# A change to a kernel

A Trainium2 kernel in Tile. Each change is traced through the code before it is run; then its result is given, and at the end why.

## The inputs

The reference program's inputs, by name, type and shape:

~~~text
x: float32 [2, 128, 64, 64]
L0_conv_embed_w: float32 [128, 128]
L0_conv_embed_b: float32 [128]
L0_conv_outc_w: float32 [128, 128]
L0_conv_outc_b: float32 [128]
L0_conv_ln_g: float32 [2, 128]
L0_conv_ln_b: float32 [2, 128]
L0_conv_in_w: float32 [2, 512, 128]
L0_conv_conv_w: float32 [2, 256, 1, 4]
L0_conv_conv_b: float32 [2, 256]
L0_conv_xproj_w: float32 [2, 40, 256]
L0_conv_dtproj_w: float32 [2, 256, 8]
L0_conv_dtproj_b: float32 [2, 256]
L0_conv_A_log: float32 [2, 256, 16]
L0_conv_ssm_D: float32 [2, 256]
L0_conv_mout_w: float32 [2, 128, 256]
L0_conv_ffn_w1: float32 [2, 512, 128]
L0_conv_ffn_b1: float32 [2, 512]
L0_conv_ffn_w2: float32 [2, 128, 512]
L0_conv_ffn_b2: float32 [2, 128]
L1_conv_Wq: float32 [128, 128, 3, 3]
L1_conv_bq: float32 [128]
L1_conv_Wk: float32 [128, 128, 3, 3]
L1_conv_bk: float32 [128]
L1_conv_Wv: float32 [128, 128, 3, 3]
L1_conv_bv: float32 [128]
L1_conv_Wo: float32 [128, 128, 1, 1]
L1_conv_bo: float32 [128]
L2_conv_wq: float32 [128, 128]
L2_conv_bq: float32 [128]
L2_conv_wk: float32 [128, 128]
L2_conv_bk: float32 [128]
L2_conv_wv: float32 [128, 128]
L2_conv_bv: float32 [128]
L2_conv_gamma: float32 [1]
L3_conv_conv_w: float32 [4, 128, 128, 3, 3]
L3_conv_conv_b: float32 [4, 128]
L3_conv_attn_in_w: float32 [384, 128]
L3_conv_attn_in_b: float32 [384]
L3_conv_attn_out_w: float32 [128, 128]
L3_conv_attn_out_b: float32 [128]
L3_conv_ln_g: float32 [128]
L3_conv_ln_b: float32 [128]
L3_conv_fus_w: float32 [128, 512]
L3_conv_fus_b: float32 [128]
~~~

## The kernel

This version passes the check below. Parts that the changes do not touch are left out, as marked.

~~~python
from contextlib import ExitStack
import concourse.bass as bass
from concourse import mybir
from concourse._compat import with_exitstack
F32 = mybir.dt.float32
AF = mybir.ActivationFunctionType
ALU = mybir.AluOpType
AX = mybir.AxisListType
PSUM = bass.MemoryType.PSUM
ACT = mybir.EngineType.Activation
B, C, H, W = 2, 128, 64, 64
N = H * W
P = 128
CH = 512
NCH = N // CH
RPC = CH // W
NL = 2
DS = 16
DI = 2 * C
NJ = DI // P
R = (C + 15) // 16
NX = R + 2 * DS
KC = 4
NH = 8
HD = C // NH
SCALES = (1, 2, 4, 8)
NS = len(SCALES)
LN_EPS = 1e-5
EXP_LN_SET = "natural_log_exp_and_others"
K_ID, K_CM, K_HS, K_VS, K_ONE = 0, 128, 256, 512, 528
NK = 656
_VEC = [("embed_b", 1), ("outc_b", 1)]
# ... lines 33 to 41 left out
VEC, NV = {}, 0
# ... lines 43 to 45 left out
WL_IN, WL_XP, WL_MO, WL_W1, WL_W2 = 0, 512, 592, 848, 1360
NWL = 1872
WS_O, WS_Q, WS_K, WS_V, WS_IN, WS_OUT, WS_FUS = 0, 128, 256, 384, 512, 896, 1024
NWS = 1536
@with_exitstack
def tile_conv_seq(ctx: ExitStack, tc, x, consts, vecs, wemb, wlay, wconv, wdt, wqkv, wsmall, wms, out):
    nc = tc.nc
    kp = ctx.enter_context(tc.tile_pool(name="const", bufs=1))
    kc = kp.tile([P, NK], F32, name="kc")
    vec = kp.tile([P, NV], F32, name="vec")
    we = kp.tile([P, 2, C], F32, name="we")
    ws = kp.tile([P, NWS], F32, name="ws")
    xt = kp.tile([P, B, H + 2, W + 2], F32, name="xt")
    nc.sync.dma_start(kc, consts)
    nc.sync.dma_start(vec, vecs)
    nc.sync.dma_start(we, wemb)
    def xv(b, c):
        return xt[:, b, 1 + c * RPC : 1 + (c + 1) * RPC, 1 : W + 1]
    def rows(ap):
        return ap.rearrange("p (h w) -> p h w", w=W)
    for b in range(B):
# ... lines 67 to 73 left out
    cm = kc[:, K_CM : K_CM + P]
    ones = kc[:, K_ONE : K_ONE + P]
    def v1(name, i=0):
        return vec[:, VEC[name] + i : VEC[name] + i + 1]
    def pick(row, k, m=P):
        return ident[:k, row : row + 1].to_broadcast([k, m])
    def layer_norm(n, src, centred, dst, g, beta, sp, mm, mmtag, stat, stattag):
        var = stat.tile([8, CH], F32, name="var", tag=stattag)
        for i in range(n):
            pc = mm.tile([P, CH], F32, name="pc", tag=mmtag)
            nc.tensor.matmul(pc, lhsT=cm, rhs=src(i), start=True, stop=True)
            nc.vector.tensor_copy(centred(i), pc)
            sq = sp.tile([P, CH], F32, name="sq", tag="sq", bufs=2)
            nc.scalar.activation(sq, pc, AF.Square)
            at = K_VS + 8 - i
            nc.tensor.matmul(var[:n], lhsT=kc[:, at : at + n], rhs=sq, start=(i == 0), stop=(i == n - 1))
        ve = sp.tile([8, CH], F32, name="ve", tag="ve", bufs=1)
        nc.vector.tensor_scalar(ve[:n], var[:n], LN_EPS, None, ALU.add)
        rs = sp.tile([8, CH], F32, name="rs", tag="rs", bufs=1)
        nc.scalar.activation(rs[:n], ve[:n], AF.Ln)
        nc.scalar.activation(rs[:n], rs[:n], AF.Exp, scale=-0.5)
        nt = sp.tile([8, CH], F32, name="nt", tag="sq", bufs=2)
        nc.vector.tensor_tensor(nt[:n], rs[:n], rs[:n], ALU.mult)
        nc.vector.tensor_tensor(nt[:n], nt[:n], ve[:n], ALU.mult)
        nc.vector.tensor_scalar(nt[:n], nt[:n], -0.5, 1.5, ALU.mult, ALU.add)
        nc.vector.tensor_tensor(rs[:n], rs[:n], nt[:n], ALU.mult)
        for i in range(n):
            pr = mm.tile([P, CH], F32, name="pr", tag=mmtag)
            nc.tensor.matmul(pr, lhsT=pick(i, n), rhs=rs[:n], start=True, stop=True)
            nc.vector.scalar_tensor_tensor(dst(i), centred(i), g, pr, ALU.mult, ALU.mult)
            nc.vector.tensor_scalar(dst(i), dst(i), beta, None, ALU.add)
    with ExitStack() as s, tc.manual_schedule(engines={ACT}):
        wp = s.enter_context(tc.tile_pool(name="l0w", bufs=1))
        sp = s.enter_context(tc.tile_pool(name="l0s", bufs=1))
        mm = s.enter_context(tc.tile_pool(name="l0mm", bufs=2, space=PSUM))
        bc = s.enter_context(tc.tile_pool(name="l0bc", bufs=2, space=PSUM))
        dap = s.enter_context(tc.tile_pool(name="l0da", bufs=3, space=PSUM))
        yp = s.enter_context(tc.tile_pool(name="l0y", bufs=1, space=PSUM))
        sel = wp.tile([P, 32], F32, name="sel")
        nc.vector.tensor_reduce(sel, ident.rearrange("p (q m) -> p m q", q=4), AX.X, ALU.add)
        fsel = wp.tile([P, 4, 4, 32], F32, name="fsel")
        for g in range(4):
            nc.vector.tensor_copy(fsel[:, g], ident[:, 32 * g : 32 * g + 32].unsqueeze(1).to_broadcast([P, 4, 32]))
        bsel = wp.tile([NX, 2 * DS, 32], F32, name="bsel")
        nc.vector.tensor_copy(bsel, ident[:NX, R:NX].unsqueeze(2).to_broadcast([NX, 2 * DS, 32]))
        def four(g):
            return fsel[:, g].rearrange("p q d -> p (q d)")
        def rep(at):
            return bsel[:, at : at + 4].rearrange("p q d -> p (q d)")
        nc.scalar.preload_act_table_set(EXP_LN_SET)
        wl, wu, wd, am = [], [], [], []
        for l in range(NL):
            w = wp.tile([P, NWL], F32, name=f"wl{l}")
            nc.sync.dma_start(w, wlay[l])
            cw = sp.tile([P, KC, DI], F32, name="cw", tag="h", bufs=6)
            nc.sync.dma_start(cw.rearrange("p k d -> p (k d)"), wconv[l : l + 1, :].to_broadcast([P, KC * DI]))
            d = wp.tile([R, DI], F32, name=f"wd{l}")
            nc.sync.dma_start(d, wdt[l])
            u = wp.tile([P, KC, DI], F32, name=f"wu{l}")
            for k in range(KC):
                nc.vector.tensor_tensor(u[:, k, :], w[:, WL_IN : WL_IN + DI], cw[:, k, :], ALU.mult)
            an = wp.tile([P, NJ * DS], F32, name=f"an{l}")
            nc.scalar.activation(an, vec[:, VEC[f"A_log{l}"] : VEC[f"A_log{l}"] + NJ * DS], AF.Exp)
            nc.vector.tensor_scalar(an, an, -1.0, None, ALU.mult)
            a = wp.tile([P, NJ, 4, 4], F32, name=f"am{l}")
            for g in range(4):
                pa = mm.tile([P, NJ, DS], F32, name="pa", tag="mm")
# ... lines 141 to 147 left out
        for b in range(B):
            def tv(c, b=b):
                return xv(b, c)
            for c in range(NCH):
                pe = mm.tile([P, CH], F32, name="pe", tag="mm")
                nc.tensor.matmul(pe, lhsT=we[:, 0, :], rhs=tv(c), start=True, stop=True)
                nc.scalar.activation(tv(c), rows(pe), AF.Identity, bias=v1("embed_b"))
            for l in range(NL):
                w, u_w, d_w, a_l = wl[l], wu[l], wd[l], am[l]
                g, beta = v1(f"ln_g{l}"), v1(f"ln_b{l}")
                xn = sp.tile([P, KC - 1 + N], F32, name="xn", tag="xn")
                nc.gpsimd.memset(xn[:, : KC - 1], 0.0)
                def xc(c, xn=xn):
                    return xn[:, KC - 1 + c * CH : KC - 1 + (c + 1) * CH]
                layer_norm(NCH, tv, xc, xc, g, beta, sp, bc, "bc", mm, "mm")
                carry = sp.tile([P, NJ, 4, 4], F32, name="carry", tag="carry", bufs=2)
                nc.gpsimd.memset(carry, 0.0)
                us, zs, dts, dtus, bcs = {}, {}, {}, {}, {}
                def project(c):
                    us[c] = sp.tile([P, NJ, CH], F32, name="u", tag="u", bufs=2)
                    zs[c] = sp.tile([P, NJ, CH], F32, name="z", tag="z", bufs=2)
                    for j in range(NJ):
                        pu = mm.tile([P, CH], F32, name="pu", tag="mm")
                        for k in range(KC):
                            nc.tensor.matmul(
                                pu, lhsT=u_w[:, k, j * P : (j + 1) * P], rhs=xn[:, c * CH + k : c * CH + k + CH],
                                start=(k == 0), stop=(k == KC - 1),
                            )
                        nc.scalar.activation(us[c][:, j, :], pu, AF.Silu, bias=v1(f"conv_b{l}", j))
                        pz = mm.tile([P, CH], F32, name="pz", tag="mm")
                        at = WL_IN + DI + j * P
                        nc.tensor.matmul(pz, lhsT=w[:, at : at + P], rhs=xc(c), start=True, stop=True)
                        nc.scalar.activation(zs[c][:, j, :], pz, AF.Silu)
                    nc.scalar.preload_act_table_set(EXP_LN_SET)
                def prepare(c):
                    pd = mm.tile([NX, CH], F32, name="pd", tag="mm")
                    for j in range(NJ):
                        at = WL_XP + j * NX
                        nc.tensor.matmul(pd, lhsT=w[:, at : at + NX], rhs=us[c][:, j, :], start=(j == 0), stop=(j == NJ - 1))
                    dbl = sp.tile([NX, CH], F32, name="dbl", tag="dbl", bufs=2)
                    nc.scalar.copy(dbl, pd)
                    bcs[c] = dbl
                    dt = dts[c] = sp.tile([P, NJ, CH], F32, name="dt", tag="dt", bufs=2)
                    dtu = dtus[c] = sp.tile([P, NJ, CH], F32, name="dtu", tag="dtu", bufs=2)
                    e = sp.tile([P, NJ, CH], F32, name="e", tag="e")
                    w1 = sp.tile([P, NJ, CH], F32, name="w1", tag="w1")
                    for j in range(NJ):
                        pt = mm.tile([P, CH], F32, name="pt", tag="mm")
                        nc.tensor.matmul(pt, lhsT=d_w[:, j * P : (j + 1) * P], rhs=dbl[:R], start=True, stop=True)
                        nc.scalar.activation(e[:, j, :], pt, AF.Abs, bias=v1(f"dt_b{l}", j))
                        nc.vector.tensor_scalar(dt[:, j, :], pt, v1(f"dt_b{l}", j), 0.0, ALU.add, ALU.max)
                    nc.scalar.activation(e, e, AF.Exp, scale=-1.0)
                    nc.vector.tensor_scalar(w1, e, 1.0, None, ALU.add)
                    nc.vector.scalar_tensor_tensor(e, w1, 1.0, e, ALU.subtract, ALU.subtract)
                    nc.vector.tensor_tensor(dt, dt, e, ALU.subtract)
                    nc.scalar.activation(w1, w1, AF.Ln)
                    nc.vector.tensor_tensor(dt, dt, w1, ALU.add)
                    nc.vector.tensor_tensor(dtu, dt, us[c], ALU.mult)
                def spread_bc(c):
                    dbl = bcs.pop(c)
                    for i, name in enumerate(("bb", "cb")):
                        o = sp.tile([P, 4, CH], F32, name=name, tag=name)
                        for m in range(4):
                            pb = mm.tile([P, CH], F32, name="pb", tag="mm")
                            nc.tensor.matmul(pb, lhsT=rep(i * DS + 4 * m), rhs=dbl, start=True, stop=True)
                            nc.scalar.copy(o[:, m, :], pb)
                        bcs[c, i] = o
                def scan(c, between):
                    dt, dtu, bb, cb = dts.pop(c), dtus.pop(c), bcs.pop((c, 0)), bcs.pop((c, 1))
                    u, z = us.pop(c), zs.pop(c)
                    for j in range(NJ):
                        py = yp.tile([P, CH], F32, name="py", tag="y")
                        hs = []
                        for g in range(4):
                            pdt = bc.tile([P, CH], F32, name="pdt", tag="bc")
                            nc.tensor.matmul(pdt, lhsT=four(g), rhs=dt[:, j, :], start=True, stop=True)
                            pdu = bc.tile([P, CH], F32, name="pdu", tag="bc")
                            nc.tensor.matmul(pdu, lhsT=four(g), rhs=dtu[:, j, :], start=True, stop=True)
                            h = sp.tile([P, 4, CH], F32, name="h", tag="h", bufs=6)
                            hs.append(h)
                            nc.vector.tensor_tensor(h, bb, pdu.unsqueeze(1).to_broadcast([P, 4, CH]), ALU.mult)
                            for m in range(4):
                                da = dap.tile([P, CH], F32, name="da", tag="da")
                                nc.scalar.activation(da, pdt, AF.Exp, scale=a_l[:, j, g, m : m + 1])
                                nc.vector.tensor_tensor_scan(h[:, m, :], da, h[:, m, :], carry[:, j, g, m : m + 1], ALU.mult, ALU.add)
                            nc.gpsimd.tensor_copy(carry[:, j, g, :].unsqueeze(2), h[:, :, CH - 1 : CH])
                            nc.gpsimd.tensor_tensor(h, h, cb, ALU.mult)
                            between(4 * j + g)
                        for m in range(4):
                            for g in range(4):
                                nc.tensor.matmul(
                                    py[32 * g : 32 * g + 32, :], lhsT=sel, rhs=hs[g][:, m, :], start=(m == 0), stop=(m == 3),
                                    tile_position=(0, 32 * g),
                                )
                        nc.vector.scalar_tensor_tensor(u[:, j, :], u[:, j, :], v1(f"ssm_D{l}", j), py, ALU.mult, ALU.add)
                    nc.gpsimd.tensor_tensor(z, z, u, ALU.mult)
                    po = mm.tile([P, CH], F32, name="po", tag="mm")
                    for j in range(NJ):
                        at = WL_MO + j * P
                        nc.tensor.matmul(po, lhsT=w[:, at : at + P], rhs=z[:, j, :], start=(j == 0), stop=(j == NJ - 1))
                    nc.vector.tensor_tensor(tv(c), tv(c), rows(po), ALU.add)
                project(0)
                prepare(0)
                spread_bc(0)
                for c in range(NCH):
                    def between(i, c=c):
                        if c + 1 < NCH and i == 2:
                            project(c + 1)
                        if c + 1 < NCH and i == 4:
                            prepare(c + 1)
                    scan(c, between)
                    if c + 1 < NCH:
                        spread_bc(c + 1)
                x2 = sp.tile([P, KC - 1 + N], F32, name="x2", tag="xn")
                def x2v(c, x2=x2):
                    return x2[:, KC - 1 + c * CH : KC - 1 + (c + 1) * CH]
                layer_norm(NCH, tv, x2v, x2v, g, beta, sp, bc, "bc", mm, "mm")
                for c in range(NCH):
                    hid = [sp.tile([P, 2, CH], F32, name=f"hid{i}", tag="uz"[i], bufs=2) for i in range(2)]
                    for f in range(4):
                        ph = dap.tile([P, CH], F32, name="ph", tag="da")
                        at = WL_W1 + f * P
                        nc.tensor.matmul(ph, lhsT=w[:, at : at + P], rhs=x2v(c), start=True, stop=True)
                        nc.scalar.activation(hid[f // 2][:, f % 2, :], ph, AF.Gelu, bias=v1(f"ffn_b1{l}", f))
                    pf = mm.tile([P, CH], F32, name="pf", tag="mm")
                    for f in range(4):
                        at = WL_W2 + f * P
                        nc.tensor.matmul(pf, lhsT=w[:, at : at + P], rhs=hid[f // 2][:, f % 2, :], start=(f == 0), stop=(f == 3))
                    nc.vector.scalar_tensor_tensor(tv(c), rows(pf), v1(f"ffn_b2{l}"), tv(c), ALU.add, ALU.add)
                nc.scalar.preload_act_table_set(EXP_LN_SET)
            for c in range(NCH):
                xr = sp.tile([P, CH], F32, name="xr", tag="e" if c % 2 else "w1")
                nc.sync.dma_start(xr, x[b, :, c * RPC : (c + 1) * RPC, :].rearrange("c h w -> c (h w)"))
                po = mm.tile([P, CH], F32, name="po2", tag="mm")
                nc.tensor.matmul(po, lhsT=we[:, 1, :], rhs=tv(c), start=True, stop=True)
                nc.vector.scalar_tensor_tensor(tv(c), rows(po), v1("outc_b"), rows(xr), ALU.add, ALU.add)
    wbig = ctx.enter_context(tc.tile_pool(name="wbig", bufs=1))
    wq = wbig.tile([P, 3, 9, C], F32, name="wq", tag="wbig")
    nc.sync.dma_start(wq, wqkv)
    nc.sync.dma_start(ws, wsmall)
    QG = 256
    with ExitStack() as s:
        sp = s.enter_context(tc.tile_pool(name="ats", bufs=1))
        pss = s.enter_context(tc.tile_pool(name="atps", bufs=2, space=PSUM))
        pst = s.enter_context(tc.tile_pool(name="atpt", bufs=2, space=PSUM))
        psa = s.enter_context(tc.tile_pool(name="atpa", bufs=1, space=PSUM))
        psm = s.enter_context(tc.tile_pool(name="atpm", bufs=1, space=PSUM))
        def attention(b, project, biases, scale, finish):
            q = sp.tile([P, N], F32, name="q", tag="q")
            k = sp.tile([P, N], F32, name="k", tag="k")
            vt = sp.tile([P, N // P, C], F32, name="vt", tag="vt")
            for which in (1, 2, 0):
                for c2 in range(NCH // 2):
                    pp = pss.tile([P, 2, CH], F32, name="pp", tag="s")
# ... lines 302 to 307 left out
                    vs = sp.tile([P, 2, CH], F32, name="vs", tag="vs", bufs=1)
                    nc.scalar.activation(vs, pp, AF.Identity, bias=biases[which])
                    for i in range(2):
                        pt = pst.tile([P, 4, P], F32, name="pvt", tag="t")
# ... lines 312 to 315 left out
            for grp in range(N // QG):
                pts = [sp.tile([P, 4, QG], F32, name="pt", tag="pt", bufs=10) for _ in range(NCH)]
                rec = sp.tile([P, 2], F32, name="rec", tag="rec", bufs=2)
                for it in range(QG // P):
                    qa = grp * QG + it * P
                    sc = sp.tile([P, N], F32, name="sc", tag="sc", bufs=3)
                    mx = sp.tile([P, NCH // 2], F32, name="mx", tag="mx", bufs=3)
                    for c2 in range(NCH // 2):
                        pq = pss.tile([P, 2, CH], F32, name="pq", tag="s")
# ... lines 325 to 329 left out
                    nm = sp.tile([P, 1], F32, name="nm", tag="nm", bufs=3)
                    nc.vector.tensor_reduce(nm, mx, AX.X, ALU.max)
                    nc.vector.tensor_scalar(nm, nm, -scale, None, ALU.mult)
                    sm = sp.tile([P, 1], F32, name="sm", tag="sm", bufs=3)
                    nc.scalar.activation(sc, sc, AF.Exp, bias=nm, scale=scale, accum_out=sm)
                    nc.vector.reciprocal(rec[:, it : it + 1], sm)
                    for c in range(NCH):
                        pt = pst.tile([P, 4, P], F32, name="ptt", tag="t")
# ... lines 338 to 341 left out
                po = psa.tile([P, QG], F32, name="po", tag="acc")
                for jt in range(N // P):
                    nc.tensor.matmul(po, lhsT=vt[:, jt, :], rhs=pts[jt // 4][:, jt % 4, :], start=(jt == 0), stop=(jt == N // P - 1))
                pr = psm.tile([P, QG], F32, name="pr", tag="m")
                for it in range(QG // P):
                    dg = sp.tile([P, P], F32, name="dg", tag="dg", bufs=2)
                    nc.vector.tensor_scalar(dg, ident, rec[:, it : it + 1], None, ALU.mult)
                    nc.tensor.matmul(pr[:, it * P : (it + 1) * P], lhsT=ones, rhs=dg, start=True, stop=True)
                rb = sp.tile([P, QG], F32, name="rb", tag="rb", bufs=2)
                nc.scalar.copy(rb, pr)
                on = sp.tile([P, QG], F32, name="on", tag="on", bufs=2)
                nc.vector.tensor_tensor(on, po, rb, ALU.mult)
                finish(grp, on)
        def xg(b, grp):
            r = QG // W
            return xt[:, b, 1 + grp * r : 1 + (grp + 1) * r, 1 : W + 1]
        for b in range(B):
            def project(which, c, ps, b=b):
                for tap in range(9):
                    dy, dx = divmod(tap, 3)
                    rhs = xt[:, b, c * RPC + dy : (c + 1) * RPC + dy, dx : dx + W]
                    nc.tensor.matmul(ps, lhsT=wq[:, which, tap, :], rhs=rhs, start=(tap == 0), stop=(tap == 8))
            def finish(grp, on, b=b):
                p2 = psm.tile([P, QG], F32, name="p2", tag="m")
                nc.tensor.matmul(p2, lhsT=ws[:, WS_O : WS_O + C], rhs=on, start=True, stop=True)
                nc.vector.scalar_tensor_tensor(xg(b, grp), rows(p2), v1("bo1"), xg(b, grp), ALU.add, ALU.add)
            attention(b, project, [v1("bq1"), v1("bk1"), v1("bv1")], float(C) ** -0.5, finish)
        wm = wbig.tile([P, NS, 9, C], F32, name="wm", tag="wbig")
        nc.sync.dma_start(wm, wms)
        for b in range(B):
            def project(which, c, ps, b=b):
                at = WS_Q + which * C
                nc.tensor.matmul(ps, lhsT=ws[:, at : at + C], rhs=xv(b, c), start=True, stop=True)
            def finish(grp, on, b=b):
                nc.vector.scalar_tensor_tensor(xg(b, grp), rows(on), v1("gamma"), xg(b, grp), ALU.mult, ALU.add)
            attention(b, project, [v1("bq2"), v1("bk2"), v1("bv2")], 1.0, finish)
    with ExitStack() as s:
        sp = s.enter_context(tc.tile_pool(name="mss", bufs=1))
        mm = s.enter_context(tc.tile_pool(name="msmm", bufs=3, space=PSUM))
        st = s.enter_context(tc.tile_pool(name="msst", bufs=1, space=PSUM))
        pbp = s.enter_context(tc.tile_pool(name="mspb", bufs=2, space=PSUM))
        pac = s.enter_context(tc.tile_pool(name="mspa", bufs=2, space=PSUM))
        spread = sp.tile([P, NS, NS, P], F32, name="spread")
# ... lines 385 to 389 left out
        for b in range(B):
            up, dif = {}, {}
            prev, off, cnt = xt[:, b], 1, 1
            for si in range(1, NS):
                sc_ = SCALES[si]
                hh = H // sc_
                t1 = sp.tile([P, 2 * hh, hh], F32, name=f"t1_{si}", tag="prod", bufs=2)
                sm = sp.tile([P, hh, hh], F32, name=f"sm_{si}", tag=f"sum{si}")
# ... lines 398 to 400 left out
                xs = sp.tile([P, hh + 2, hh + 2], F32, name=f"xs_{si}", tag=f"xs{si}")
# ... lines 402 to 404 left out
                fl = sp.tile([P, hh, hh], F32, name=f"fl_{si}", tag="res")
                rn = min(hh, CH // hh)
                for r0 in range(0, hh, rn):
                    pc = mm.tile([P, CH], F32, name="pcs", tag="mm")
# ... lines 409 to 418 left out
                df = sp.tile([P, hh - 1, hh], F32, name=f"df_{si}", tag="prod", bufs=2)
                nc.vector.tensor_tensor(df, fl[:, 1:, :], fl[:, : hh - 1, :], ALU.subtract)
                ru = up[si] = sp.tile([P, H, hh], F32, name=f"ru_{si}", tag=f"ru{si}")
# ... lines 422 to 428 left out
                dc = dif[si] = sp.tile([P, H, hh - 1], F32, name=f"dc_{si}", tag=f"dc{si}")
                nc.vector.tensor_tensor(dc, ru[:, :, 1:], ru[:, :, : hh - 1], ALU.subtract)
            def features(c):
                f = sp.tile([P, NS, CH], F32, name="f", tag="f", bufs=2)
                pf = mm.tile([P, CH], F32, name="pf0", tag="mm")
# ... lines 434 to 451 left out
                for m in range(3):
                    o = sp.tile([P, NS, CH], F32, name=f"qkv{m}", tag=f"qkv{m}", bufs=2 if m == 2 else 1)
                    for si in range(NS):
                        pq = mm.tile([P, CH], F32, name="pqkv", tag="mm")
# ... lines 456 to 460 left out
            def mix(c, f, qkv):
                q, k, v = qkv
                psc = pac.tile([P, CH], F32, name="psc", tag="acc")
                for si in range(NS):
                    pr = sp.tile([P, NS, CH], F32, name="prod", tag="prod", bufs=2)
# ... lines 466 to 472 left out
                ssb = sp.tile([P, CH], F32, name="ssb", tag="sq", bufs=2)
                nc.scalar.copy(ssb, psc)
                pt = mm.tile([P, CH], F32, name="pst", tag="mm")
# ... lines 476 to 479 left out
                mx = sp.tile([P, g4], F32, name="mx4", tag="mx4")
                nc.vector.tensor_reduce(mx, ptv, AX.X, ALU.max)
                ex = sp.tile([P, g4, NS], F32, name="ex", tag="ex")
                nc.vector.tensor_tensor(ex, ptv, mx.unsqueeze(2).to_broadcast([P, g4, NS]), ALU.subtract)
                nc.scalar.activation(ex, ex, AF.Exp, scale=float(HD) ** -0.5)
                sm = sp.tile([P, g4], F32, name="sm4", tag="sm4")
# ... lines 486 to 489 left out
                pb = mm.tile([P, CH], F32, name="ptb", tag="mm")
                for a in range(4):
                    nc.tensor.transpose(pb[:, a * P : (a + 1) * P], exf[:, a * P : (a + 1) * P], ident)
                at_ = sp.tile([P, CH], F32, name="at", tag="at")
                nc.scalar.copy(at_, pb)
                res = sp.tile([P, NS, CH], F32, name="res", tag="res", bufs=1)
                for si in range(NS):
                    po = pac.tile([P, CH], F32, name="po3", tag="acc")
                    for ti in range(NS):
                        pw = pbp.tile([P, CH], F32, name="pw", tag="pb")
                        nc.tensor.matmul(pw, lhsT=spread[:, si, ti, :], rhs=at_, start=True, stop=True)
                        ov = sp.tile([P, CH], F32, name="ov", tag="ov", bufs=3)
# ... lines 502 to 504 left out
                def rv(i):
                    return res[:, i, :]
                layer_norm(NS, rv, rv, rv, v1("ln_g3"), v1("ln_b3"), sp, mm, "mm", st, "stat")
                pf = pac.tile([P, CH], F32, name="pfus", tag="acc")
# ... lines 509 to 511 left out
                ot = sp.tile([P, CH], F32, name="ot", tag="ot", bufs=2)
# ... lines 513 to 522 left out
    def cols(a):
        a = a.reshape(-1, P, *a.shape[1:])
        return np.moveaxis(a, 1, 0).reshape(P, -1)
# ... lines 526 to 528 left out
        for name, key in (
            ("ln_g", "ln_g"), ("ln_b", "ln_b"), ("conv_b", "conv_b"), ("dt_b", "dtproj_b"), ("ssm_D", "ssm_D"),
            ("ffn_b1", "ffn_b1"), ("ffn_b2", "ffn_b2"), ("A_log", "A_log"),
        ):
# ... lines 533 to 569 left out
_ORDER = ["x", "consts", "vecs", "wemb", "wlay", "wconv", "wdt", "wqkv", "wsmall", "wms"]
def kernel(**inputs):
# ... lines 572 to 578 left out
    for name in _ORDER:
        a = np.ascontiguousarray(laid[name])
        arrays[f"in_{name}"] = a
        args.append(nc.dram_tensor(f"in_{name}", a.shape, mybir.dt.from_np(a.dtype), kind="ExternalInput").ap())
    args.append(nc.dram_tensor("out_0", (B, C, H, W), F32, kind="ExternalOutput").ap())
# ... lines 584 to 588 left out
~~~

## The check

Each version is built for the chip and then run in the instruction-level simulator with its race detector on. The run must end, and the outputs must be finite and agree with the reference within bounds. A version can fail by a data race, a semaphore race, a deadlock, NaN or inf, wrong values, a read of memory that it has not written, or a refusal by the build. The simulator fills memory that was never written with NaN and refuses most reads of bytes that still belong to an earlier tile. Tile gives a tile its slot at its first write; tiles of one tag take their slots in the order in which the code first writes them, while other ready work may be reordered; a deadlock over slots is found when the kernel is built.

## Change 1, to the kernel above

~~~diff
--- before.py
+++ after.py
@@ -26,6 +26,7 @@
 SCALES = (1, 2, 4, 8)
 NS = len(SCALES)
 LN_EPS = 1e-5
+BCB = 2
 EXP_LN_SET = "natural_log_exp_and_others"
 K_ID, K_CM, K_HS, K_VS, K_ONE = 0, 128, 256, 512, 528
 NK = 656
@@ -102,12 +103,12 @@
             nc.tensor.matmul(pr, lhsT=pick(i, n), rhs=rs[:n], start=True, stop=True)
             nc.vector.scalar_tensor_tensor(dst(i), centred(i), g, pr, ALU.mult, ALU.mult)
             nc.vector.tensor_scalar(dst(i), dst(i), beta, None, ALU.add)
-    with ExitStack() as s, tc.manual_schedule(engines={ACT}):
+    with ExitStack() as s, tc.manual_schedule():
         wp = s.enter_context(tc.tile_pool(name="l0w", bufs=1))
         sp = s.enter_context(tc.tile_pool(name="l0s", bufs=1))
         mm = s.enter_context(tc.tile_pool(name="l0mm", bufs=2, space=PSUM))
-        bc = s.enter_context(tc.tile_pool(name="l0bc", bufs=2, space=PSUM))
-        dap = s.enter_context(tc.tile_pool(name="l0da", bufs=3, space=PSUM))
+        bc = s.enter_context(tc.tile_pool(name="l0bc", bufs=3, space=PSUM))
+        dap = s.enter_context(tc.tile_pool(name="l0da", bufs=2, space=PSUM))
         yp = s.enter_context(tc.tile_pool(name="l0y", bufs=1, space=PSUM))
         sel = wp.tile([P, 32], F32, name="sel")
         nc.vector.tensor_reduce(sel, ident.rearrange("p (q m) -> p m q", q=4), AX.X, ALU.add)
@@ -125,7 +126,7 @@
         for l in range(NL):
             w = wp.tile([P, NWL], F32, name=f"wl{l}")
             nc.sync.dma_start(w, wlay[l])
-            cw = sp.tile([P, KC, DI], F32, name="cw", tag="h", bufs=6)
+            cw = sp.tile([P, KC, DI], F32, name="cw", tag="h", bufs=5)
             nc.sync.dma_start(cw.rearrange("p k d -> p (k d)"), wconv[l : l + 1, :].to_broadcast([P, KC * DI]))
             d = wp.tile([R, DI], F32, name=f"wd{l}")
             nc.sync.dma_start(d, wdt[l])
@@ -145,142 +146,296 @@
             wl.append(w), wu.append(u), wd.append(d), am.append(a)
         for c in range(NCH):
             nc.sync.dma_start(xv(1, c), x[1, :, c * RPC : (c + 1) * RPC, :])
-        for b in range(B):
-            def tv(c, b=b):
-                return xv(b, c)
-            for c in range(NCH):
-                pe = mm.tile([P, CH], F32, name="pe", tag="mm")
-                nc.tensor.matmul(pe, lhsT=we[:, 0, :], rhs=tv(c), start=True, stop=True)
-                nc.scalar.activation(tv(c), rows(pe), AF.Identity, bias=v1("embed_b"))
-            for l in range(NL):
-                w, u_w, d_w, a_l = wl[l], wu[l], wd[l], am[l]
-                g, beta = v1(f"ln_g{l}"), v1(f"ln_b{l}")
-                xn = sp.tile([P, KC - 1 + N], F32, name="xn", tag="xn")
-                nc.gpsimd.memset(xn[:, : KC - 1], 0.0)
-                def xc(c, xn=xn):
-                    return xn[:, KC - 1 + c * CH : KC - 1 + (c + 1) * CH]
-                layer_norm(NCH, tv, xc, xc, g, beta, sp, bc, "bc", mm, "mm")
-                carry = sp.tile([P, NJ, 4, 4], F32, name="carry", tag="carry", bufs=2)
-                nc.gpsimd.memset(carry, 0.0)
-                us, zs, dts, dtus, bcs = {}, {}, {}, {}, {}
-                def project(c):
-                    us[c] = sp.tile([P, NJ, CH], F32, name="u", tag="u", bufs=2)
-                    zs[c] = sp.tile([P, NJ, CH], F32, name="z", tag="z", bufs=2)
-                    for j in range(NJ):
-                        pu = mm.tile([P, CH], F32, name="pu", tag="mm")
-                        for k in range(KC):
-                            nc.tensor.matmul(
-                                pu, lhsT=u_w[:, k, j * P : (j + 1) * P], rhs=xn[:, c * CH + k : c * CH + k + CH],
-                                start=(k == 0), stop=(k == KC - 1),
-                            )
-                        nc.scalar.activation(us[c][:, j, :], pu, AF.Silu, bias=v1(f"conv_b{l}", j))
-                        pz = mm.tile([P, CH], F32, name="pz", tag="mm")
-                        at = WL_IN + DI + j * P
-                        nc.tensor.matmul(pz, lhsT=w[:, at : at + P], rhs=xc(c), start=True, stop=True)
-                        nc.scalar.activation(zs[c][:, j, :], pz, AF.Silu)
-                    nc.scalar.preload_act_table_set(EXP_LN_SET)
-                def prepare(c):
-                    pd = mm.tile([NX, CH], F32, name="pd", tag="mm")
-                    for j in range(NJ):
-                        at = WL_XP + j * NX
-                        nc.tensor.matmul(pd, lhsT=w[:, at : at + NX], rhs=us[c][:, j, :], start=(j == 0), stop=(j == NJ - 1))
-                    dbl = sp.tile([NX, CH], F32, name="dbl", tag="dbl", bufs=2)
-                    nc.scalar.copy(dbl, pd)
-                    bcs[c] = dbl
-                    dt = dts[c] = sp.tile([P, NJ, CH], F32, name="dt", tag="dt", bufs=2)
-                    dtu = dtus[c] = sp.tile([P, NJ, CH], F32, name="dtu", tag="dtu", bufs=2)
-                    e = sp.tile([P, NJ, CH], F32, name="e", tag="e")
-                    w1 = sp.tile([P, NJ, CH], F32, name="w1", tag="w1")
-                    for j in range(NJ):
-                        pt = mm.tile([P, CH], F32, name="pt", tag="mm")
-                        nc.tensor.matmul(pt, lhsT=d_w[:, j * P : (j + 1) * P], rhs=dbl[:R], start=True, stop=True)
-                        nc.scalar.activation(e[:, j, :], pt, AF.Abs, bias=v1(f"dt_b{l}", j))
-                        nc.vector.tensor_scalar(dt[:, j, :], pt, v1(f"dt_b{l}", j), 0.0, ALU.add, ALU.max)
-                    nc.scalar.activation(e, e, AF.Exp, scale=-1.0)
-                    nc.vector.tensor_scalar(w1, e, 1.0, None, ALU.add)
-                    nc.vector.scalar_tensor_tensor(e, w1, 1.0, e, ALU.subtract, ALU.subtract)
-                    nc.vector.tensor_tensor(dt, dt, e, ALU.subtract)
-                    nc.scalar.activation(w1, w1, AF.Ln)
-                    nc.vector.tensor_tensor(dt, dt, w1, ALU.add)
-                    nc.vector.tensor_tensor(dtu, dt, us[c], ALU.mult)
-                def spread_bc(c):
-                    dbl = bcs.pop(c)
-                    for i, name in enumerate(("bb", "cb")):
-                        o = sp.tile([P, 4, CH], F32, name=name, tag=name)
-                        for m in range(4):
-                            pb = mm.tile([P, CH], F32, name="pb", tag="mm")
-                            nc.tensor.matmul(pb, lhsT=rep(i * DS + 4 * m), rhs=dbl, start=True, stop=True)
-                            nc.scalar.copy(o[:, m, :], pb)
-                        bcs[c, i] = o
-                def scan(c, between):
-                    dt, dtu, bb, cb = dts.pop(c), dtus.pop(c), bcs.pop((c, 0)), bcs.pop((c, 1))
-                    u, z = us.pop(c), zs.pop(c)
-                    for j in range(NJ):
-                        py = yp.tile([P, CH], F32, name="py", tag="y")
-                        hs = []
-                        for g in range(4):
-                            pdt = bc.tile([P, CH], F32, name="pdt", tag="bc")
-                            nc.tensor.matmul(pdt, lhsT=four(g), rhs=dt[:, j, :], start=True, stop=True)
-                            pdu = bc.tile([P, CH], F32, name="pdu", tag="bc")
-                            nc.tensor.matmul(pdu, lhsT=four(g), rhs=dtu[:, j, :], start=True, stop=True)
-                            h = sp.tile([P, 4, CH], F32, name="h", tag="h", bufs=6)
-                            hs.append(h)
-                            nc.vector.tensor_tensor(h, bb, pdu.unsqueeze(1).to_broadcast([P, 4, CH]), ALU.mult)
-                            for m in range(4):
-                                da = dap.tile([P, CH], F32, name="da", tag="da")
-                                nc.scalar.activation(da, pdt, AF.Exp, scale=a_l[:, j, g, m : m + 1])
-                                nc.vector.tensor_tensor_scan(h[:, m, :], da, h[:, m, :], carry[:, j, g, m : m + 1], ALU.mult, ALU.add)
-                            nc.gpsimd.tensor_copy(carry[:, j, g, :].unsqueeze(2), h[:, :, CH - 1 : CH])
-                            nc.gpsimd.tensor_tensor(h, h, cb, ALU.mult)
-                            between(4 * j + g)
-                        for m in range(4):
-                            for g in range(4):
-                                nc.tensor.matmul(
-                                    py[32 * g : 32 * g + 32, :], lhsT=sel, rhs=hs[g][:, m, :], start=(m == 0), stop=(m == 3),
-                                    tile_position=(0, 32 * g),
-                                )
-                        nc.vector.scalar_tensor_tensor(u[:, j, :], u[:, j, :], v1(f"ssm_D{l}", j), py, ALU.mult, ALU.add)
-                    nc.gpsimd.tensor_tensor(z, z, u, ALU.mult)
-                    po = mm.tile([P, CH], F32, name="po", tag="mm")
-                    for j in range(NJ):
-                        at = WL_MO + j * P
-                        nc.tensor.matmul(po, lhsT=w[:, at : at + P], rhs=z[:, j, :], start=(j == 0), stop=(j == NJ - 1))
-                    nc.vector.tensor_tensor(tv(c), tv(c), rows(po), ALU.add)
-                project(0)
-                prepare(0)
-                spread_bc(0)
-                for c in range(NCH):
-                    def between(i, c=c):
-                        if c + 1 < NCH and i == 2:
-                            project(c + 1)
-                        if c + 1 < NCH and i == 4:
-                            prepare(c + 1)
-                    scan(c, between)
-                    if c + 1 < NCH:
-                        spread_bc(c + 1)
-                x2 = sp.tile([P, KC - 1 + N], F32, name="x2", tag="xn")
-                def x2v(c, x2=x2):
-                    return x2[:, KC - 1 + c * CH : KC - 1 + (c + 1) * CH]
-                layer_norm(NCH, tv, x2v, x2v, g, beta, sp, bc, "bc", mm, "mm")
-                for c in range(NCH):
-                    hid = [sp.tile([P, 2, CH], F32, name=f"hid{i}", tag="uz"[i], bufs=2) for i in range(2)]
-                    for f in range(4):
-                        ph = dap.tile([P, CH], F32, name="ph", tag="da")
-                        at = WL_W1 + f * P
-                        nc.tensor.matmul(ph, lhsT=w[:, at : at + P], rhs=x2v(c), start=True, stop=True)
-                        nc.scalar.activation(hid[f // 2][:, f % 2, :], ph, AF.Gelu, bias=v1(f"ffn_b1{l}", f))
-                    pf = mm.tile([P, CH], F32, name="pf", tag="mm")
-                    for f in range(4):
-                        at = WL_W2 + f * P
-                        nc.tensor.matmul(pf, lhsT=w[:, at : at + P], rhs=hid[f // 2][:, f % 2, :], start=(f == 0), stop=(f == 3))
-                    nc.vector.scalar_tensor_tensor(tv(c), rows(pf), v1(f"ffn_b2{l}"), tv(c), ALU.add, ALU.add)
-                nc.scalar.preload_act_table_set(EXP_LN_SET)
-            for c in range(NCH):
-                xr = sp.tile([P, CH], F32, name="xr", tag="e" if c % 2 else "w1")
+        items = [(b, l, c) for b in range(B) for l in range(NL) for c in range(NCH)]
+        NI, NST, NSL = len(items), 8, 32
+        st = [{} for _ in items]
+        carries = {}
+        prev_xn = [None]
+        def has(i):
+            return 0 <= i < NI
+        def vl(name, i, k=0):
+            return v1(f"{name}{items[i][1]}", k)
+        def tv(i):
+            b, _, c = items[i]
+            return xv(b, c)
+        def mmt(name, p=P):
+            return mm.tile([p, CH], F32, name=name, tag="mm")
+        def embed(i):
+            if items[i][1] == 0:
+                st[i]["pe"] = mmt("pe")
+                nc.tensor.matmul(st[i]["pe"], lhsT=we[:, 0, :], rhs=tv(i), start=True, stop=True)
+        def embed_out(i):
+            if items[i][1] == 0:
+                nc.scalar.activation(tv(i), rows(st[i].pop("pe")), AF.Identity, bias=v1("embed_b"))
+        def ln_centre(w, k, i):
+            pc = w["pc", k] = mmt("pc")
+            nc.tensor.matmul(pc, lhsT=cm, rhs=tv(i), start=True, stop=True)
+        def ln_square(w, k, i):
+            if "sq" not in w:
+                w["sq"] = sp.tile([P, 2, CH], F32, name="sq", tag="tmp", bufs=2)
+                w["cen"] = sp.tile([P, 2, CH], F32, name="cen", tag="cen")
+            pc = w.pop(("pc", k))
+            nc.scalar.activation(w["sq"][:, k, :], pc, AF.Square)
+            nc.scalar.copy(w["cen"][:, k, :], pc)
+        def ln_var(w, n):
+            var = w["var"] = mmt("var", 2)
+            for k in range(n):
+                at = K_VS + 8 - k
+                nc.tensor.matmul(var[:n], lhsT=kc[:, at : at + n], rhs=w["sq"][:, k, :], start=(k == 0), stop=(k == n - 1))
+        def ln_eps(w, n):
+            w["ve"] = sp.tile([2, CH], F32, name="ve", tag="ve")
+            nc.vector.tensor_scalar(w["ve"][:n], w.pop("var")[:n], LN_EPS, None, ALU.add)
+        def ln_rs(w, n):
+            w["rs"] = sp.tile([2, CH], F32, name="rs", tag="rs")
+            nc.scalar.activation(w["rs"][:n], w["ve"][:n], AF.Ln)
+            nc.scalar.activation(w["rs"][:n], w["rs"][:n], AF.Exp, scale=-0.5)
+        def ln_newton(w, n):
+            rs, ve = w["rs"][:n], w["ve"][:n]
+            nt = sp.tile([2, CH], F32, name="nt", tag="nt")
+            nc.gpsimd.tensor_tensor(nt[:n], rs, rs, ALU.mult)
+            nc.gpsimd.tensor_tensor(nt[:n], nt[:n], ve, ALU.mult)
+            nc.gpsimd.tensor_scalar(nt[:n], nt[:n], -0.5, 1.5, ALU.mult, ALU.add)
+            nc.gpsimd.tensor_tensor(rs, rs, nt[:n], ALU.mult)
+        def ln_spread(w, k, n):
+            w["pr", k] = mmt("pr")
+            nc.tensor.matmul(w["pr", k], lhsT=pick(k, n), rhs=w["rs"][:n], start=True, stop=True)
+        def ln_scale(w, k, i):
+            cen = w["cen"][:, k, :]
+            nc.vector.scalar_tensor_tensor(cen, cen, vl("ln_g", i), w.pop(("pr", k)), ALU.mult, ALU.mult)
+        def ln_shift(w, k, i, second):
+            if second:
+                dst = st[i]["x2"] = sp.tile([P, CH], F32, name="x2", tag="x2")
+            else:
+                xn = st[i]["xn"] = sp.tile([P, KC - 1 + CH], F32, name="xn", tag="xn", bufs=2)
+                if items[i][2] == 0:
+                    nc.gpsimd.memset(xn[:, : KC - 1], 0.0)
+                else:
+                    nc.gpsimd.tensor_copy(xn[:, : KC - 1], prev_xn[0][:, CH : CH + KC - 1])
+                prev_xn[0] = xn
+                dst = xn[:, KC - 1 :]
+            nc.scalar.activation(dst, w["cen"][:, k, :], AF.Identity, bias=vl("ln_b", i))
+        def pu_taps(i, j, ks):
+            w = st[i]
+            if ks[0] == 0:
+                if j == 0:
+                    w["u"] = sp.tile([P, NJ, CH], F32, name="u", tag="u", bufs=3)
+                w["pu"] = mmt("pu")
+            for k in ks:
+                nc.tensor.matmul(
+                    w["pu"], lhsT=wu[items[i][1]][:, k, j * P : (j + 1) * P], rhs=w["xn"][:, k : k + CH],
+                    start=(k == 0), stop=(k == KC - 1),
+                )
+        def pu_out(i, j):
+            nc.scalar.activation(st[i]["u"][:, j, :], st[i].pop("pu"), AF.Identity, bias=vl("conv_b", i, j))
+        def pz_mm(i, j):
+            if j == 0:
+                st[i]["z"] = sp.tile([P, NJ, CH], F32, name="z", tag="z", bufs=2)
+            at = WL_IN + DI + j * P
+            st[i]["pz"] = mmt("pz")
+            nc.tensor.matmul(st[i]["pz"], lhsT=wl[items[i][1]][:, at : at + P], rhs=st[i]["xn"][:, KC - 1 :], start=True, stop=True)
+        def pz_out(i, j):
+            nc.scalar.copy(st[i]["z"][:, j, :], st[i].pop("pz"))
+        def silu(i):
+            for k in "uz":
+                nc.scalar.activation(st[i][k], st[i][k], AF.Silu)
+            nc.scalar.preload_act_table_set(EXP_LN_SET)
+        def xproj(i):
+            w = st[i]
+            pd = w["pd"] = mmt("pd", NX)
+            for j in range(NJ):
+                at = WL_XP + j * NX
+                nc.tensor.matmul(pd, lhsT=wl[items[i][1]][:, at : at + NX], rhs=w["u"][:, j, :], start=(j == 0), stop=(j == NJ - 1))
+        def xproj_out(i):
+            st[i]["dbl"] = sp.tile([NX, CH], F32, name="dbl", tag="dbl")
+            nc.scalar.copy(st[i]["dbl"], st[i].pop("pd"))
+        def dtproj(i, j):
+            st[i]["pt", j] = mmt("pt")
+            nc.tensor.matmul(st[i]["pt", j], lhsT=wd[items[i][1]][:, j * P : (j + 1) * P], rhs=st[i]["dbl"][:R], start=True, stop=True)
+        def dt_abs(i, j):
+            w = st[i]
+            if j == 0:
+                w["e"] = sp.tile([P, NJ, CH], F32, name="e", tag="tmp", bufs=2)
+                w["dt"] = sp.tile([P, NJ, CH], F32, name="dt", tag="dt", bufs=2)
+            pt = w.pop(("pt", j))
+            nc.scalar.activation(w["e"][:, j, :], pt, AF.Abs, bias=vl("dt_b", i, j))
+            nc.vector.tensor_scalar(w["dt"][:, j, :], pt, vl("dt_b", i, j), 0.0, ALU.add, ALU.max)
+        def dt_exp(i):
+            w = st[i]
+            nc.scalar.activation(w["e"], w["e"], AF.Exp, scale=-1.0)
+        def dt_one(i):
+            w = st[i]
+            w["w1"] = sp.tile([P, NJ, CH], F32, name="w1", tag="tmp", bufs=2)
+            nc.scalar.activation(w["w1"], w["e"], AF.Identity, bias=one)
+        def dt_rest(i):
+            w = st[i]
+            nc.vector.scalar_tensor_tensor(w["e"], w["w1"], 1.0, w["e"], ALU.subtract, ALU.subtract)
+            nc.scalar.activation(w["w1"], w["w1"], AF.Ln)
+        def dt_sum(i):
+            w = st[i]
+            nc.vector.tensor_tensor(w["dt"], w["dt"], w["e"], ALU.subtract)
+        def dt_end(i):
+            w = st[i]
+            w["dtu"] = sp.tile([P, NJ, CH], F32, name="dtu", tag="dtu")
+            nc.gpsimd.tensor_tensor(w["dt"], w["dt"], w["w1"], ALU.add)
+            nc.gpsimd.tensor_tensor(w["dtu"], w["dt"], w["u"], ALU.mult)
+        def bc_mm(i, q, m):
+            w = st[i]
+            if m == 0:
+                w["bc", q] = sp.tile([P, 4, CH], F32, name=("bb", "cb")[q], tag=("bb", "cb")[q], bufs=BCB)
+            w["pb"] = mmt("pb")
+            nc.tensor.matmul(w["pb"], lhsT=rep(q * DS + 4 * m), rhs=w["dbl"], start=True, stop=True)
+            nc.scalar.copy(w["bc", q][:, m, :], w.pop("pb"))
+        def spread_dt(g):
+            i, s_ = divmod(g, NST)
+            pdt = st[i]["pdt", s_] = bc.tile([P, CH], F32, name="pdt", tag="bc")
+            nc.tensor.matmul(pdt, lhsT=four(s_ % 4), rhs=st[i]["dt"][:, s_ // 4, :], start=True, stop=True)
+        def spread_dtu(g):
+            i, s_ = divmod(g, NST)
+            pdu = st[i]["pdu", s_] = bc.tile([P, CH], F32, name="pdu", tag="bc")
+            nc.tensor.matmul(pdu, lhsT=four(s_ % 4), rhs=st[i]["dtu"][:, s_ // 4, :], start=True, stop=True)
+        def times_b(g):
+            i, s_ = divmod(g, NST)
+            h = st[i]["h", s_] = sp.tile([P, 4, CH], F32, name="h", tag="h", bufs=5)
+            pdu = st[i].pop(("pdu", s_))
+            nc.vector.tensor_tensor(h, st[i]["bc", 0], pdu.unsqueeze(1).to_broadcast([P, 4, CH]), ALU.mult)
+        def decay(t):
+            g, m = divmod(t, 4)
+            i, s_ = divmod(g, NST)
+            j, gg = divmod(s_, 4)
+            da = st[i]["da", s_, m] = dap.tile([P, CH], F32, name="da", tag="da")
+            nc.scalar.activation(da, st[i]["pdt", s_], AF.Exp, scale=am[items[i][1]][:, j, gg, m : m + 1])
+        def scan(t):
+            g, m = divmod(t, 4)
+            i, s_ = divmod(g, NST)
+            j, gg = divmod(s_, 4)
+            b, l, c = items[i]
+            if (b, l) not in carries:
+                carries[b, l] = sp.tile([P, NJ, 4, 4], F32, name="carry", tag="carry", bufs=2)
+                nc.gpsimd.memset(carries[b, l], 0.0)
+            h, da = st[i]["h", s_], st[i].pop(("da", s_, m))
+            nc.vector.tensor_tensor_scan(h[:, m, :], da, h[:, m, :], carries[b, l][:, j, gg, m : m + 1], ALU.mult, ALU.add)
+            if m == 3:
+                nc.gpsimd.tensor_copy(carries[b, l][:, j, gg, :].unsqueeze(2), h[:, :, CH - 1 : CH])
+                nc.gpsimd.tensor_tensor(h, h, st[i]["bc", 1], ALU.mult)
+        def y_pair(g):
+            i, s_ = divmod(g, NST)
+            j, gg = divmod(s_, 4)
+            if gg == 0:
+                st[i]["py", j] = yp.tile([P, CH], F32, name="py", tag="y")
+            py = st[i]["py", j]
+            for m in range(4):
+                for k in range(2):
+                    r = 32 * (gg + k)
+                    nc.tensor.matmul(
+                        py[r : r + 32, :], lhsT=sel, rhs=st[i]["h", s_ + k][:, m, :], start=(m == 0), stop=(m == 3),
+                        tile_position=(0, r),
+                    )
+        def y_out(i, j):
+            u = st[i]["u"][:, j, :]
+            nc.vector.scalar_tensor_tensor(u, u, vl("ssm_D", i, j), st[i].pop(("py", j)), ALU.mult, ALU.add)
+        def gate(i):
+            nc.gpsimd.tensor_tensor(st[i]["z"], st[i]["z"], st[i]["u"], ALU.mult)
+        def mix_out(i):
+            po = st[i]["po"] = mmt("po")
+            for j in range(NJ):
+                at = WL_MO + j * P
+                nc.tensor.matmul(po, lhsT=wl[items[i][1]][:, at : at + P], rhs=st[i]["z"][:, j, :], start=(j == 0), stop=(j == NJ - 1))
+        def mix_add(i):
+            nc.vector.tensor_tensor(tv(i), tv(i), rows(st[i].pop("po")), ALU.add)
+        def ffn_up(i, f):
+            w = st[i]
+            if f == 0:
+                w["hid"] = sp.tile([P, 4, CH], F32, name="hid", tag="h", bufs=5)
+            ph = mmt("ph")
+            at = WL_W1 + f * P
+            nc.tensor.matmul(ph, lhsT=wl[items[i][1]][:, at : at + P], rhs=w["x2"], start=True, stop=True)
+            nc.scalar.activation(w["hid"][:, f, :], ph, AF.Identity, bias=vl("ffn_b1", i, f))
+        def gelu(i):
+            nc.scalar.activation(st[i]["hid"], st[i]["hid"], AF.Gelu)
+            nc.scalar.preload_act_table_set(EXP_LN_SET)
+        def ffn_down(i, fs):
+            if fs[0] == 0:
+                st[i]["pf"] = mmt("pf")
+            for f in fs:
+                at = WL_W2 + f * P
+                nc.tensor.matmul(st[i]["pf"], lhsT=wl[items[i][1]][:, at : at + P], rhs=st[i]["hid"][:, f, :], start=(f == 0), stop=(f == 3))
+        def ffn_add(i):
+            b, l, c = items[i]
+            if l == NL - 1:
+                xr = st[i]["xr"] = sp.tile([P, CH], F32, name="xr", tag="xr")
                 nc.sync.dma_start(xr, x[b, :, c * RPC : (c + 1) * RPC, :].rearrange("c h w -> c (h w)"))
-                po = mm.tile([P, CH], F32, name="po2", tag="mm")
-                nc.tensor.matmul(po, lhsT=we[:, 1, :], rhs=tv(c), start=True, stop=True)
-                nc.vector.scalar_tensor_tensor(tv(c), rows(po), v1("outc_b"), rows(xr), ALU.add, ALU.add)
+            nc.vector.scalar_tensor_tensor(tv(i), rows(st[i].pop("pf")), vl("ffn_b2", i), tv(i), ALU.add, ALU.add)
+        def out_mm(i):
+            if items[i][1] == NL - 1:
+                st[i]["po"] = mmt("po2")
+                nc.tensor.matmul(st[i]["po"], lhsT=we[:, 1, :], rhs=tv(i), start=True, stop=True)
+        def out_add(i):
+            if items[i][1] == NL - 1:
+                nc.vector.scalar_tensor_tensor(tv(i), rows(st[i].pop("po")), v1("outc_b"), rows(st[i].pop("xr")), ALU.add, ALU.add)
+            st[i].clear()
+        def background(i):
+            todo = [[] for _ in range(NSL)]
+            def at(t, f, *a):
+                todo[t].append((f, a))
+            n, p, q, r = i + 1, i - 1, i - 2, i + 2
+            if has(q):
+                at(3, gelu, q)
+                at(6, ffn_down, q, (0, 1)), at(7, ffn_down, q, (2, 3)), at(9, ffn_add, q)
+                at(11, out_mm, q), at(12, out_add, q)
+            if has(p):
+                at(6, y_out, p, 1), at(6, gate, p)
+                at(8, mix_out, p), at(10, mix_add, p)
+            if has(n):
+                at(0, pu_taps, n, 0, (0, 1)), at(1, pu_taps, n, 0, (2, 3)), at(2, pu_out, n, 0)
+                at(1, pz_mm, n, 0), at(3, pz_out, n, 0)
+                at(3, pu_taps, n, 1, (0, 1)), at(4, pu_taps, n, 1, (2, 3)), at(5, pu_out, n, 1)
+                at(5, pz_mm, n, 1), at(6, pz_out, n, 1)
+                at(11, silu, n)
+                at(14, xproj, n), at(15, xproj_out, n)
+                at(16, dtproj, n, 0), at(17, dt_abs, n, 0), at(17, dtproj, n, 1), at(18, dt_abs, n, 1)
+                at(19, dt_exp, n), at(20, dt_one, n), at(21, dt_rest, n), at(22, dt_sum, n), at(22, dt_end, n)
+                for m in range(4):
+                    at(22 + m, bc_mm, n, 0, m)
+                    at(26 + m, bc_mm, n, 1, m)
+            pair = [(k, second) for k, second in ((p, True), (r, False)) if has(k)]
+            if has(r):
+                at(10, embed, r), at(11, embed_out, r)
+            w, m = {}, len(pair)
+            for k, (it, second) in enumerate(pair):
+                at(12 + k, ln_centre, w, k, it)
+                at(13 + k, ln_square, w, k, it)
+                at(27, ln_spread, w, k, m), at(28, ln_scale, w, k, it)
+                at(29, ln_shift, w, k, it, second)
+            if pair:
+                at(15, ln_var, w, m), at(16, ln_eps, w, m), at(18, ln_rs, w, m), at(19, ln_newton, w, m)
+            if has(p):
+                for f in range(4):
+                    at(30 + f // 2, ffn_up, p, f)
+            if has(i):
+                at(23, y_out, i, 0)
+            return todo
+        one = wp.tile([P, 1], F32, name="one")
+        nc.gpsimd.memset(one, 1.0)
+        NG, NT = NI * NST, NI * NSL
+        for i in range(-2, NI + 2):
+            todo = background(i)
+            for t_ in range(NSL):
+                t = i * NSL + t_
+                g, m = divmod(t, 4)
+                if m == 0 and 0 <= g + 1 < NG:
+                    spread_dt(g + 1)
+                if m == 2 and 0 <= g + 1 < NG:
+                    spread_dtu(g + 1)
+                if m == 0 and g % 2 == 1 and 0 <= g - 3 < NG:
+                    y_pair(g - 3)
+                if 0 <= t + 2 < NT:
+                    decay(t + 2)
+                if 0 <= t < NT:
+                    scan(t)
+                if m == 3 and 0 <= g + 1 < NG:
+                    times_b(g + 1)
+                for f, a in todo[t_]:
+                    f(*a)
     wbig = ctx.enter_context(tc.tile_pool(name="wbig", bufs=1))
     wq = wbig.tile([P, 3, 9, C], F32, name="wq", tag="wbig")
     nc.sync.dma_start(wq, wqkv)
~~~

### Trace

1. The diff, hunk by hunk:
   - `BCB = 2` is new: slots for tags `bb` and `cb`.
   - `manual_schedule()` loses `engines={ACT}`. `bc` goes from 2 to 3 PSUM slots, `dap` from 3 to 2.
   - `cw` shares tag `h`, now 5 slots.
   - The nested loops become a software pipeline over 32 items and 32 steps each. In block i, `background(i)` works on n=i+1, p=i-1, q=i-2 and r=i+2. Tags and counts: `tmp` 2, `cen`, `ve`, `rs`, `nt`, `x2`, `xr`, `dbl`, `dtu` 1 each, `xn` 2, `u` 3, `z` 2, `dt` 2. Nearly every small matmul output uses tag `mm`, 2 slots. A `[P, 1]` tile `one` is added.

2. PSUM: mm 2 + bc 3 + dap 2 + yp 1 = 8 banks, and each tile is at most 512 fp32. This fits exactly.

3. SBUF, bytes per partition.
   - Const: kc 2624, we 1024, ws 6144, xt 34848, and vec about 416 (NV is partly left out); about 45056.
   - l0w: sel 128, fsel 2048, bsel 4096, wl 14976, wd 2048, wu 8192, an 256, am 256, one 32; 32032.
   - l0s: h 40960, tmp 8192, cen 4096, ve+rs+nt 6144, x2 2048, xn 4160, u 12288, z 8192, dbl 2048, dt 8192, dtu 4096, bb+cb 32768, carry 256, xr 2048; 135488.
   - Sum: about 212576 against 208 KiB = 212992, the usable size the Trainium skill's SBUF page gives approximately. It fits by a few hundred bytes. The unseen part of NV and lines 141 to 147 keep this from being certain.

4. Operand legality. GpSimd gets `ln_newton`, `dt_end`, `gate`, the carry copies and `h * cb`; all these operands are SBUF tiles, so the rule that GpSimd cannot touch PSUM holds. `ln_scale`, `ffn_add` and `y_out` each read one PSUM tensor on VectorE. `times_b` reads `bb` in SBUF and `pdu` in PSUM. These are legal.

5. Do the data arrive in order? For item r, `embed_out` is at step 11 and `ln_centre` at 12 or 13. Layer 1 of a chunk is item r, layer 0 is r-8, whose `ffn_add` ran in block r-6, before block r-2. `xn` gets its first three columns by memset when c is 0, otherwise from `prev_xn[0]`. For n, `dt` and `dtu` are written at step 22 and first spread at 28 and 30; `bb` is filled at 22 to 25 and read at 31. Nothing is read before it is written.

6. Tag `h`, 5 slots. The order per item is hid (step 30), h0 (31), h1 (3), h2 (7), h3 (11), h4 (15), h5 (19), h6 (23), h7 (27). `y_pair` ends h0/h1 at 12, h2/h3 at 20, h4/h5 at 28, h6/h7 at 4 of the next block; hid ends at 7. At step 3, live are old h6, h7, hid, h0, h1: five. Every later point needs at most four. The tag closes.

7. Tag `da`, 2 slots: `decay(t+2)` is written in code before `scan(t)`, which frees its slot. Is that a cycle? `scan(t)` needs only da(t), h and carry, all produced before `decay(t+2)`; ACT waits and VectorE arrives. Tag `bc`: `pdu(g+1)` at 4g+2 takes the slot of `pdu(g)`, last read by `times_b(g)` at 4g-1. Both close.

8. Tag `dtu`, 1 slot: `dt_end(n)` writes at step 22 while `dtu[i]` is last read by `spread_dtu(8i+7)` at step 26. GpSimd stalls. TensorE between those steps needs pb copies from ACT, decays and scans; the scans read carry regions and h tiles whose GpSimd work lies before step 22 (h1's multiply and the `y_pair` at 12 free the slot for h6). TensorE reaches step 26. A stall, no cycle on element-precise tracking.

9. Tag `mm` at step 28: `bc_mm` precedes `ln_scale` while pr0 and pr1 hold both slots. `ln_scale` on VectorE depends on nothing from that `bc_mm`, so it frees a slot. Only a stall.

10. Tag `z`, 2 slots: `tag="z", bufs=2`. In block i, `at(3, pz_out, n, 0)` makes the first write of z[i+1]. Who still holds z? z[i] was written in block i-1 and is gated in block i+1. z[i-1] is still to be used by `at(6, gate, p)` and `at(8, mix_out, p)`. Three tiles are needed at step 3 and two exist. Blocks -1 and 0 fill z[0] and z[1] without trouble; block 1 (n=2, p=0) is the first to need a third.

11. Does the wait close as in steps 7 to 9? Follow block 1.
    - ACT: `nc.scalar.copy(st[i]["z"][:, j, :], st[i].pop("pz"))` for item 2, j=0, at step 3, waits until `mix_out(0)` has read z[0].
    - TensorE: at step 3 `pu_taps(2, 1)` takes the mm slot freed by `pu_out` at step 2. The two mm slots now hold pz(j=0), whose reader is the waiting copy, and pu(j=1), whose reader `pu_out(2, 1)` is at step 5 on ACT, behind the copy.
    - TensorE at step 5: `pz_mm(2, 1)` needs an mm slot; neither can free.
    - `mix_out(0)` at step 8 is a TensorE matmul behind `pz_mm`, and its own `po` needs a later mm slot as well.
    
    The chain is: z[2] waits for `mix_out(0)`, that for `pz_mm(2, 1)`, that for an mm slot, and that for the copy into z[2]. It is a cycle.

12. Could reordering escape? If ACT ran `pu_out(2, 1)` first, pz(j=1) would get a slot, but its reader also writes z[2]. Then both mm slots hold pz tiles and `po`, later in the tag's order, never gets one. The cycle stands under either order.

13. Remaining tags. `u` with 3 slots: u[n] replaces u[i-2], last used at step 6 of block i-1. `tmp`: sq ends at 15, e and w1 at 22, each before its slot is taken. `bb`, `cb`, `dt`, `dbl`, `cen`, `xn` close by the same count.

14. Weighing: the cycle among `z`, `mm`, ACT and TensorE in block 1 is fixed by the printed slot counts and steps, and is met on every schedule. The SBUF total is tight but fits on the visible lines. The forecast is that slot allocation finds a deadlock when the kernel is built.

Verdict before the run: it deadlocks (chance of passing: 4 in 100).

### Result

The version deadlocked.

~~~text
DeadlockException: Deadlock detected!
Tile xr_4018 (needed by I-4019, InstDMACopy from kernel.py::366) is waiting for a slot of tag 'xr' (without tag= or offset=, a tile's tag is its name) of pool 'l0s' (bufs=1); all of that tag's slots are held by xr_3684.
Tile z_640 (needed by I-656, InstTensorCopy from kernel.py::237) is waiting for a slot of tag 'z' (without tag= or offset=, a tile's tag is its name) of pool 'l0s' (bufs=2); all of that tag's slots are held by z_233, z_353.
Tile pz_679 (needed by I-680, InstMatmult from kernel.py::235) is waiting for a slot of tag 'mm' of pool 'l0mm' (bufs=2); all of that tag's slots are held by pu_657, pz_641.
If the tiles on a line above must be live at the same time, raise bufs= for their tag or give some of them another tag.
  line 739, in kernel: with tile.TileContext(nc) as tc:
~~~

## Trying a fix

Steps 10 and 11 found it: z_640 is item 2's z, z_233 and z_353 are z[0] and z[1]; pz_679 is its `pz_mm` for j=1, while pz_641 and pu_657 hold `mm`. A repair must place z[n]'s first write after `mix_out(p)`; a third slot lacks space.

~~~diff
--- before.py
+++ after.py
@@ -388,7 +388,7 @@
             if has(n):
                 at(0, pu_taps, n, 0, (0, 1)), at(1, pu_taps, n, 0, (2, 3)), at(2, pu_out, n, 0)
-                at(1, pz_mm, n, 0), at(3, pz_out, n, 0)
+                at(9, pz_mm, n, 0), at(9, pz_out, n, 0)
                 at(3, pu_taps, n, 1, (0, 1)), at(4, pu_taps, n, 1, (2, 3)), at(5, pu_out, n, 1)
-                at(5, pz_mm, n, 1), at(6, pz_out, n, 1)
+                at(10, pz_mm, n, 1), at(10, pz_out, n, 1)
                 at(11, silu, n)
                 at(14, xproj, n), at(15, xproj_out, n)
~~~

`mix_out(p)` at step 8 now precedes the first write of z[n] at step 9, so two slots suffice. At step 9 `ffn_add` frees `pf`, and `mm` then holds only `po` and `pz`; at step 10 `mix_add` frees `po` before the second `pz`, and `silu` still follows at 11. `xn` stays live long enough. No space is added. Left are the waits on `dtu` and on `mm` at step 28, which appear to close, and the tight SBUF total. Chance of passing: 80 in 100.

The patched version passed the check.

The run confirms that the later `pz` steps end the deadlock and that values and memory use hold in the simulator; the patched version was not run on a chip. The patch cures the fault, giving up the gap between each `pz_mm` and its copy. "A repair must place" is too strong: freed space for a third slot could also serve. "A third slot lacks space" rests partly on left-out lines.

## Why change 1 failed

The rule that decides the case is that a tile keeps its slot until its last use, read or write, is done, so a tag needs as many slots as it has tiles live at once, unless a waiting write can stand until a last use that does not depend on it. That a tile gets its slot at its first write, and that the deadlock is found at build, come from the check's description; the live counts come from the code.

Before the change two slots for `z` were enough. `project(c + 1)` ran inside `scan(c, between)`, and the `po` matmuls that end `scan(c)` came before `project(c + 2)`, so only two items overlapped.

The xr line is likely a follower: that tag's slot is released only by a later `out_add`, and the patch leaves the tag unchanged.

On a chip. The build stops while the instructions are being ordered, so no program exists and nothing reaches a chip.

The trace in hindsight. Step 10 decided it, and step 11 closed the cycle through `mm`. One clause of step 7 is too broad: for the first scan of each (b, l) the carry's memset is issued inside `scan(t)`, after `decay(t+2)` in the code; it runs on GpSimd and does not wait for that decay, so the step's conclusion stands. The patched version keeps the one-slot `dtu` of step 8, the five `h` slots of step 6 and the `mm` order of step 28 that step 9 describes, so its pass settles those as stalls at most. It also settles for the build that the space of step 3 suffices, though not the exact sum, which rested partly on left-out lines. Step 13 did not treat `xr`, the tag in the message's first line.

To carry over. When a loop is rewritten as a software pipeline, count for each tag, step by step, the tiles that lie between their first write and their last read, including tiles of neighbouring items, and compare the largest count with `bufs`. Whole blocks are too coarse a measure: a patched `z` still touches three blocks, from step 9 of the first to step 8 of the third, yet two slots suffice. Where the count exceeds `bufs`, check whether the last reader stands, on its engine or through a second tag, behind the waiting write.
